# First raw multi-engine kernel: Mamba block plus ternary FFN with post-layernorm, software-pipelined over 16 blocks of 512 tokens

A Trainium2 kernel in raw Bass, reviewed for correctness before it was run.

## The reference

~~~python
import numpy as np
import jax
import jax.numpy as jnp
def _softmax(x, axis=-1):
    return jax.nn.softmax(x, axis=axis)
def _gelu(x):
    return jax.nn.gelu(x, approximate=True)
def _silu(x):
    return jax.nn.silu(x)
def _sigmoid(x):
    return jax.nn.sigmoid(x)
def _layernorm(x, axis=-1, eps=1e-05):
    m = jnp.mean(x, axis=axis, keepdims=True)
    v = jnp.var(x, axis=axis, keepdims=True)
    return (x - m) / jnp.sqrt(v + eps)
def _scatter_add(tgt, idx, src, axis=0):
    return tgt.at[idx].add(src)
def _segment_sum(src, seg, n):
    return jax.ops.segment_sum(src, seg, n)
kernel_name = 'mk_seq_postln_d1_jaxref_r8_59e7ca'
def setup_inputs(seed: int=0):
    np.random.seed(seed)
    _w = jnp.asarray
    def _L0_attn_setup():
        import jax, jax.numpy as jnp
        import numpy as np
        D_MODEL = 128
        D_STATE = 16
        D_CONV = 4
        EXPAND = 2
        D_INNER = D_MODEL * EXPAND
        def _forward(x, W_in, conv_w, conv_b, W_x, A_log, D_param, W_dt, b_dt, W_out):
            B, L, _ = x.shape
            xz = x @ W_in.T
            x_ssm, z = jnp.split(xz, 2, axis=-1)
            xc = jnp.transpose(x_ssm, (0, 2, 1))
            xc = jax.lax.conv_general_dilated(xc, conv_w, window_strides=(1,), padding=[(D_CONV - 1, 0)], feature_group_count=D_INNER, dimension_numbers=('NCH', 'OIH', 'NCH'))
            xc = xc + conv_b[None, :, None]
            x_ssm = jax.nn.silu(jnp.transpose(xc, (0, 2, 1)))
            proj = x_ssm @ W_x.T
            B_ssm = proj[..., :D_STATE]
            C_ssm = proj[..., D_STATE:2 * D_STATE]
            dt = jax.nn.softplus(proj[..., -1:] * W_dt[:, 0] + b_dt)
            A = -jnp.exp(A_log)
            def step(h, inp):
                dt_t, Bt, Ct, xt = inp
                dA = jnp.exp(dt_t[..., None] * A)
                h = dA * h + (xt * dt_t)[..., None] * Bt[:, None, :]
                y = jnp.einsum('bdn,bn->bd', h, Ct)
                return (h, y)
            h0 = jnp.zeros((B, D_INNER, D_STATE), x.dtype)
            inputs = (jnp.transpose(dt, (1, 0, 2)), jnp.transpose(B_ssm, (1, 0, 2)), jnp.transpose(C_ssm, (1, 0, 2)), jnp.transpose(x_ssm, (1, 0, 2)))
            _, ys = jax.lax.scan(step, h0, inputs)
            y = jnp.transpose(ys, (1, 0, 2)) + x_ssm * D_param
            y = y * jax.nn.silu(z)
            return y @ W_out.T
        key = jax.random.key(seed)
        ks = jax.random.split(key, 10)
        B, L = (2, 256)
        x = jax.random.normal(ks[0], (B, L, D_MODEL), jnp.float32)
        W_in = jax.random.normal(ks[1], (2 * D_INNER, D_MODEL), jnp.float32) * (1.0 / np.sqrt(D_MODEL))
        conv_w = jax.random.normal(ks[2], (D_INNER, 1, D_CONV), jnp.float32) * (1.0 / np.sqrt(D_CONV))
        conv_b = jax.random.normal(ks[3], (D_INNER,), jnp.float32) * 0.1
        W_x = jax.random.normal(ks[4], (2 * D_STATE + 1, D_INNER), jnp.float32) * (1.0 / np.sqrt(D_INNER))
        A_log = jnp.log(jnp.abs(jax.random.normal(ks[5], (D_INNER, D_STATE), jnp.float32)) + 0.0001)
        D_param = jnp.ones((D_INNER,), jnp.float32)
        W_dt = jax.random.normal(ks[6], (D_INNER, 1), jnp.float32)
        b_dt = jax.random.normal(ks[7], (D_INNER,), jnp.float32) * 0.1
        W_out = jax.random.normal(ks[8], (D_MODEL, D_INNER), jnp.float32) * (1.0 / np.sqrt(D_INNER))
        return {'x': x, 'W_in': W_in, 'conv_w': conv_w, 'conv_b': conv_b, 'W_x': W_x, 'A_log': A_log, 'D_param': D_param, 'W_dt': W_dt, 'b_dt': b_dt, 'W_out': W_out}
    _L0_attn_in = _L0_attn_setup()
    def _L0_ffn_setup():
        import jax, jax.numpy as jnp
        import numpy as np
        D_IN, D_HID = (128, 512)
        def _ternary(key, shape):
            return jax.random.randint(key, shape, -1, 2).astype(jnp.float32)
        def _tlin(x, w, s):
            return jnp.einsum('bsi,oi->bso', x, w) * s
        key = jax.random.key(seed)
        ks = jax.random.split(key, 12)
        inv = lambda fan: 1.0 / np.sqrt(fan).astype(np.float32)
        return {'x': jax.random.normal(ks[0], (4, 256, D_IN), dtype=jnp.float32), 'w1_w': _ternary(ks[1], (D_HID, D_IN)), 'w1_s': jax.random.uniform(ks[2], (D_HID,), dtype=jnp.float32) * inv(D_IN), 'w2_w': _ternary(ks[3], (D_HID, D_IN)), 'w2_s': jax.random.uniform(ks[4], (D_HID,), dtype=jnp.float32) * inv(D_IN), 'h1_w': _ternary(ks[5], (D_HID, D_HID)), 'h1_s': jax.random.uniform(ks[6], (D_HID,), dtype=jnp.float32) * inv(D_HID), 'h2_w': _ternary(ks[7], (D_HID, D_HID)), 'h2_s': jax.random.uniform(ks[8], (D_HID,), dtype=jnp.float32) * inv(D_HID), 'w3_w': _ternary(ks[9], (D_IN, D_HID)), 'w3_s': jax.random.uniform(ks[10], (D_IN,), dtype=jnp.float32) * inv(D_HID)}
    _L0_ffn_in = _L0_ffn_setup()
    _d = {'L0_attn_x': _L0_attn_in['x'], 'L0_attn_W_in': _L0_attn_in['W_in'], 'L0_attn_conv_w': _L0_attn_in['conv_w'], 'L0_attn_conv_b': _L0_attn_in['conv_b'], 'L0_attn_W_x': _L0_attn_in['W_x'], 'L0_attn_A_log': _L0_attn_in['A_log'], 'L0_attn_D_param': _L0_attn_in['D_param'], 'L0_attn_W_dt': _L0_attn_in['W_dt'], 'L0_attn_b_dt': _L0_attn_in['b_dt'], 'L0_attn_W_out': _L0_attn_in['W_out'], 'L0_ffn_w1_w': _L0_ffn_in['w1_w'], 'L0_ffn_w1_s': _L0_ffn_in['w1_s'], 'L0_ffn_w2_w': _L0_ffn_in['w2_w'], 'L0_ffn_w2_s': _L0_ffn_in['w2_s'], 'L0_ffn_h1_w': _L0_ffn_in['h1_w'], 'L0_ffn_h1_s': _L0_ffn_in['h1_s'], 'L0_ffn_h2_w': _L0_ffn_in['h2_w'], 'L0_ffn_h2_s': _L0_ffn_in['h2_s'], 'L0_ffn_w3_w': _L0_ffn_in['w3_w'], 'L0_ffn_w3_s': _L0_ffn_in['w3_s']}
    _x0 = _d['L0_attn_x']
    _d['L0_attn_x'] = jax.random.normal(jax.random.fold_in(jax.random.key(seed), 1), (32, 256, 128), dtype=_x0.dtype)
    del _x0
    return _d
def reference(L0_attn_x, L0_attn_W_in, L0_attn_conv_w, L0_attn_conv_b, L0_attn_W_x, L0_attn_A_log, L0_attn_D_param, L0_attn_W_dt, L0_attn_b_dt, L0_attn_W_out, L0_ffn_w1_w, L0_ffn_w1_s, L0_ffn_w2_w, L0_ffn_w2_s, L0_ffn_h1_w, L0_ffn_h1_s, L0_ffn_h2_w, L0_ffn_h2_s, L0_ffn_w3_w, L0_ffn_w3_s):
    def _L0_attn_ref(x, W_in, conv_w, conv_b, W_x, A_log, D_param, W_dt, b_dt, W_out):
        import jax, jax.numpy as jnp
        import numpy as np
        D_MODEL = 128
        D_STATE = 16
        D_CONV = 4
        EXPAND = 2
        D_INNER = D_MODEL * EXPAND
        def _forward(x, W_in, conv_w, conv_b, W_x, A_log, D_param, W_dt, b_dt, W_out):
            B, L, _ = x.shape
            xz = x @ W_in.T
            x_ssm, z = jnp.split(xz, 2, axis=-1)
            xc = jnp.transpose(x_ssm, (0, 2, 1))
            xc = jax.lax.conv_general_dilated(xc, conv_w, window_strides=(1,), padding=[(D_CONV - 1, 0)], feature_group_count=D_INNER, dimension_numbers=('NCH', 'OIH', 'NCH'))
            xc = xc + conv_b[None, :, None]
            x_ssm = jax.nn.silu(jnp.transpose(xc, (0, 2, 1)))
            proj = x_ssm @ W_x.T
            B_ssm = proj[..., :D_STATE]
            C_ssm = proj[..., D_STATE:2 * D_STATE]
            dt = jax.nn.softplus(proj[..., -1:] * W_dt[:, 0] + b_dt)
            A = -jnp.exp(A_log)
            def step(h, inp):
                dt_t, Bt, Ct, xt = inp
                dA = jnp.exp(dt_t[..., None] * A)
                h = dA * h + (xt * dt_t)[..., None] * Bt[:, None, :]
                y = jnp.einsum('bdn,bn->bd', h, Ct)
                return (h, y)
            h0 = jnp.zeros((B, D_INNER, D_STATE), x.dtype)
            inputs = (jnp.transpose(dt, (1, 0, 2)), jnp.transpose(B_ssm, (1, 0, 2)), jnp.transpose(C_ssm, (1, 0, 2)), jnp.transpose(x_ssm, (1, 0, 2)))
            _, ys = jax.lax.scan(step, h0, inputs)
            y = jnp.transpose(ys, (1, 0, 2)) + x_ssm * D_param
            y = y * jax.nn.silu(z)
            return y @ W_out.T
        return _forward(x, W_in, conv_w, conv_b, W_x, A_log, D_param, W_dt, b_dt, W_out)
    def _L0_ffn_ref(x, w1_w, w1_s, w2_w, w2_s, h1_w, h1_s, h2_w, h2_s, w3_w, w3_s):
        import jax, jax.numpy as jnp
        import numpy as np
        D_IN, D_HID = (128, 512)
        def _ternary(key, shape):
            return jax.random.randint(key, shape, -1, 2).astype(jnp.float32)
        def _tlin(x, w, s):
            return jnp.einsum('bsi,oi->bso', x, w) * s
        h = jax.nn.silu(_tlin(x, w1_w, w1_s)) * _tlin(x, w2_w, w2_s)
        h = jax.nn.gelu(_tlin(h, h1_w, h1_s), approximate=False)
        h = jax.nn.gelu(_tlin(h, h2_w, h2_s), approximate=False)
        return _tlin(h, w3_w, w3_s)
    x = L0_attn_x
    x = _layernorm(x + _L0_attn_ref(x, L0_attn_W_in, L0_attn_conv_w, L0_attn_conv_b, L0_attn_W_x, L0_attn_A_log, L0_attn_D_param, L0_attn_W_dt, L0_attn_b_dt, L0_attn_W_out), axis=-1)
    x = _layernorm(x + _L0_ffn_ref(x, L0_ffn_w1_w, L0_ffn_w1_s, L0_ffn_w2_w, L0_ffn_w2_s, L0_ffn_h1_w, L0_ffn_h1_s, L0_ffn_h2_w, L0_ffn_h2_s, L0_ffn_w3_w, L0_ffn_w3_s), axis=-1)
    return x
_drawn_inputs = setup_inputs
def setup_inputs(seed=0):
    import zlib
    import numpy as np
    out = dict(_drawn_inputs(seed))
    spreads = {'L0_attn_D_param': (1.0, 0.2)}
    factors = {'L0_ffn_w1_w': 8.0,
     'L0_ffn_w1_s': 8.0,
     'L0_ffn_w2_w': 8.0,
     'L0_ffn_w2_s': 8.0,
     'L0_ffn_h1_w': 8.0,
     'L0_ffn_h1_s': 8.0,
     'L0_ffn_h2_w': 8.0,
     'L0_ffn_h2_s': 8.0,
     'L0_ffn_w3_w': 8.0,
     'L0_ffn_w3_s': 8.0}
    for name, (base, spread) in spreads.items():
        noise = np.random.default_rng([zlib.crc32(name.encode()), seed]).standard_normal(out[name].shape)
        drawn = base * np.exp(spread * noise) if base else spread * noise
        out[name] = jnp.asarray(drawn.astype(out[name].dtype))
    for name, factor in factors.items():
        out[name] = (out[name] * factor).astype(out[name].dtype)
    return out
~~~

## The kernel

A first version; none has passed the check yet.

The kernel runs the selective-scan layer and the gated FFN in one program. Each round scans block j while preparing block j+1, finishing the projection and FFN of block j-1, and normalising and storing block j-2. B is broadcast to all partitions through a DRAM scratch, and C and dt by selector matmuls in fp32r with a high/low split. The scan output is summed over the 16 states by accumulating fp32 transposes in PSUM onto an x·D seed. Monotonic semaphores order every hand-off, with the steady state in a `Fori` of two rounds.

~~~python
from contextlib import ExitStack
import numpy as np
import concourse.bass as bass
from concourse import mybir
F32 = mybir.dt.float32
F32R = mybir.dt.float32r
ALU = mybir.AluOpType
ACT = mybir.ActivationFunctionType
P = 128
SEQS, SEQ, DM = 32, 256, 128
DI, NS, TAPS = 256, 16, 4
NC = DI // P
HID = 512
NH = HID // P
TB = 512
NT = TB // P
PER = TB // SEQ
NB = SEQS * SEQ // TB
UNITS = NS * NC
RING = 4
QN = 4
NQ = NS // QN
SELS = NS + 1
LO = 32
BROW = 64
EPS = 1e-5
CW, CB, AL, DP, WD, BD = 0, 4, 5, 21, 22, 23
CHP = 24
def build(nc, xT, xtok, win, wx, chp, wout, w1, w2, h1, h2, w3, scales, w3s, ident_in, sel_in, out):
    with ExitStack() as ctx:
        def sb(name, shape, dt=F32):
            return ctx.enter_context(nc.sbuf_tensor(name, shape, dt))
        def sem(name):
            return ctx.enter_context(nc.semaphore(name))
        win_sb = sb("win_sb", [P, 2 * DI])
        wpr = sb("wpr", [P, NC, P])
        wout_sb = sb("wout_sb", [P, NC, DM])
        w1_sb = sb("w1_sb", [P, HID])
        w2_sb = sb("w2_sb", [P, HID])
        h1_sb = sb("h1_sb", [P, NH, HID])
        h2_sb = sb("h2_sb", [P, NH, HID])
        w3_sb = sb("w3_sb", [P, NH, DM])
        w3s_sb = sb("w3s_sb", [P, DM])
        chp_sb = sb("chp_sb", [P, NC, CHP])
        sc_sb = sb("sc_sb", [P, 4, NH])
        negA = sb("negA", [P, NC, NS])
        ident = sb("ident", [P, P])
        diagD = sb("diagD", [P, NC, P])
        sel = sb("sel", [P, SELS, P], F32R)
        mhalf = sb("mhalf", [P, NT])
        xT_sb = sb("xT_sb", [P, 2, TB])
        xtok_sb = sb("xtok_sb", [P, 2, NT, DM])
        conv = sb("conv", [P, NC, TB])
        xs = sb("xs", [P, 2, NC, TB])
        zs = sb("zs", [P, 2, NT, DI])
        cdt = sb("cdt", [P, 2, TB], F32R)
        brow = sb("brow", [P, TB])
        relu = sb("relu", [P, NC, TB])
        soft = sb("soft", [P, NC, TB])
        dt = sb("dt", [P, 2, NC, TB])
        xdt = sb("xdt", [P, 2, NC, TB])
        bbc = sb("bbc", [P, NS, TB])
        dA = sb("dA", [P, RING, TB])
        ub = sb("ub", [P, RING, TB])
        hb = sb("hb", [P, RING, TB])
        pb = sb("pb", [P, RING, TB])
        gy = sb("gy", [P, NT, DI])
        gT = sb("gT", [P, NC, TB])
        r1 = sb("r1", [P, NT, DM])
        x1 = sb("x1", [P, NT, DM])
        x1T = sb("x1T", [P, TB])
        sg = sb("sg", [P, NH, TB])
        hid = sb("hid", [P, NH, TB])
        g1 = sb("g1", [P, NH, TB])
        g2 = hid
        r2 = sb("r2", [P, NT, DM])
        yo = sb("yo", [P, NT, DM])
        st1, mv1, ve1, rs1 = sb("st1", [P, NT, 6]), sb("mv1", [P, NT, 2]), sb("ve1", [P, NT]), sb("rs1", [P, NT])
        st2, mv2, ve2, rs2 = sb("st2", [P, NT, 6]), sb("mv2", [P, NT, 2]), sb("ve2", [P, NT]), sb("rs2", [P, NT])
        taker = sb("taker", [P, 1])
        bscr = nc.dram_tensor("bscr", [2, NS * TB], F32, kind="Internal").ap()
        G = [ctx.enter_context(nc.psum_tensor(f"G{i}", [P, TB], F32)) for i in range(4)]
        Y = [ctx.enter_context(nc.psum_tensor(f"Y{i}", [P, 2, DI], F32)) for i in range(2)]
        CB_ = [ctx.enter_context(nc.psum_tensor(f"C{i}", [P, TB], F32)) for i in range(2)]
        s_wload, s_selload = sem("s_wload"), sem("s_selload")
        s_zero, s_setup, s_aexp, s_aneg = sem("s_zero"), sem("s_setup"), sem("s_aexp"), sem("s_aneg")
        s_xT = [sem("s_xT0"), sem("s_xT1")]
        s_xtok = [sem("s_xtok0"), sem("s_xtok1")]
        s_ip = sem("s_ip")
        s_conv0 = sem("s_conv0")
        s_tap = sem("s_tap")
        s_xs = sem("s_xs")
        s_z = sem("s_z")
        s_zs = sem("s_zs")
        s_pr = sem("s_pr")
        s_cdt = sem("s_cdt")
        s_brow = sem("s_brow")
        s_bst = sem("s_bst")
        s_bbc = [sem(f"s_bbc{q}") for q in range(NQ)]
        s_dtb = sem("s_dtb")
        s_pre = sem("s_pre")
        s_soft = sem("s_soft")
        s_dt = sem("s_dt")
        s_xdt = sem("s_xdt")
        s_dA = sem("s_dA")
        s_u = sem("s_u")
        s_h = sem("s_h")
        s_cb = sem("s_cb")
        s_p = sem("s_p")
        s_y = sem("s_y")
        s_gy = sem("s_gy")
        s_gt = sem("s_gt")
        s_gts = sem("s_gts")
        s_op = sem("s_op")
        s_r1 = sem("s_r1")
        s_l1 = sem("s_l1")
        s_rs1 = sem("s_rs1")
        s_x1 = sem("s_x1")
        s_x1t = sem("s_x1t")
        s_x1s = sem("s_x1s")
        s_ga, s_sg = sem("s_ga"), sem("s_sg")
        s_up, s_hid = sem("s_up"), sem("s_hid")
        s_h1, s_g1 = sem("s_h1"), sem("s_g1")
        s_h2, s_g2 = sem("s_h2"), sem("s_g2")
        s_w3 = sem("s_w3")
        s_r2 = sem("s_r2")
        s_l2, s_rs2, s_yo = sem("s_l2"), sem("s_rs2"), sem("s_yo")
        s_out = sem("s_out")
        NW = 22
        def halves(x):
            return x.rearrange("p (s t) -> p s t", s=PER)
        def rounds(eng, run):
            run(0, 0, False, True, True, False, False)
            run(1, 1, False, True, True, True, False)
            with eng.Fori(0, (NB - 4) // 2) as i:
                run(i * 2 + 2, 0, False, True, True, True, True)
                run(i * 2 + 3, 1, False, True, True, True, True)
            run(NB - 2, 0, False, True, True, True, True)
            run(NB - 1, 1, True, True, False, True, True)
            run(NB, 0, True, False, False, True, True)
            run(NB + 1, 1, True, False, False, False, True)
        block = ctx.enter_context(nc.Block())
        @block.sync
        def _(sp):
            def load_xT(b, par):
                sp.dma_start(xT_sb[:, par, :], xT[:, bass.ts(b, TB)]).then_inc(s_xT[par], 16)
            def broadcast_B(b, par, first):
                sp.wait_ge(s_brow, b + 1)
                sp.dma_start(bscr[par].rearrange("(n t) -> n t", n=NS), brow[BROW:BROW + NS, :]).then_inc(s_bst, 16)
                sp.wait_ge(s_bst, 16 * b + 16)
                for q in range(NQ):
                    if not first:
                        sp.wait_ge(s_u, UNITS * (b - 1) + NC * QN * (q + 1))
                    piece = bscr[par:par + 1, q * QN * TB:(q + 1) * QN * TB]
                    sp.dma_start(bbc[:, q * QN:(q + 1) * QN, :].rearrange("p n t -> p (n t)"),
                                 piece.to_broadcast([P, QN * TB])).then_inc(s_bbc[q], 16)
            sp.dma_start(win_sb[:], win).then_inc(s_wload, 16)
            load_xT(0, 0)
            sp.dma_start(chp_sb[:], chp).then_inc(s_wload, 16)
            load_xT(1, 1)
            sp.dma_start(ident[:], ident_in).then_inc(s_wload, 16)
            sp.dma_start(bbc[:, 0:5, :].rearrange("p n t -> p (n t)")[:, 0:SELS * P],
                         sel_in).then_inc(s_selload, 16)
            sp.wait_ge(s_zero, 2)
            for c in range(NC):
                rows = wx[c * P:(c + 1) * P, :]
                for at, lo, hi in ((0, NS, 2 * NS + 1), (LO, NS, 2 * NS + 1), (BROW, 0, NS)):
                    sp.dma_start(wpr[:, c, at:at + hi - lo], rows[:, lo:hi]).then_inc(s_wload, 16)
            sp.dma_start(wout_sb[:], wout.rearrange("(c p) m -> p c m", p=P)).then_inc(s_wload, 16)
            sp.dma_start(w1_sb[:], w1).then_inc(s_wload, 16)
            sp.dma_start(w2_sb[:], w2).then_inc(s_wload, 16)
            for k in range(2):
                sl = slice(k * NH // 2, (k + 1) * NH // 2)
                sp.dma_start(h1_sb[:, sl, :], h1.rearrange("(c p) m -> p c m", p=P)[:, sl, :]).then_inc(s_wload, 16)
                sp.dma_start(h2_sb[:, sl, :], h2.rearrange("(c p) m -> p c m", p=P)[:, sl, :]).then_inc(s_wload, 16)
            for k in range(NH):
                sp.dma_start(w3_sb[:, k, :], w3[k * P:(k + 1) * P, :]).then_inc(s_wload, 16)
            sp.dma_start(w3s_sb[:], w3s.to_broadcast([P, DM])).then_inc(s_wload, 16)
            sp.dma_start(sc_sb[:], scales).then_inc(s_wload, 16)
            sp.wait_ge(s_setup, 2)
            broadcast_B(0, 0, True)
            def run(j, par, last, scan, front, back, tail):
                if scan and front and not (isinstance(j, int) and j + 2 >= NB):
                    sp.wait_ge(s_z, 2 * j + 2)
                    load_xT(j + 2, par)
                if scan:
                    if back and not (isinstance(j, int) and j < 2):
                        sp.wait_ge(s_r1, j - 1)
                    sp.dma_start(xtok_sb[:, par, :, :],
                                 xtok[bass.ts(j, TB), :].rearrange("(t p) m -> p t m", p=P)).then_inc(s_xtok[par], 16)
                if tail:
                    sp.wait_ge(s_yo, j - 1)
                    sp.dma_start(out[bass.ts(j - 2, TB), :].rearrange("(t p) m -> p t m", p=P),
                                 yo[:]).then_inc(s_out, 16)
                if front:
                    broadcast_B(j + 1, 1 - par, False)
            rounds(sp, run)
            sp.wait_ge(s_out, 16 * NB)
        @block.gpsimd
        def _(pool):
            def dt_and_xdt(b, par):
                for c in range(NC):
                    pool.wait_ge(s_soft, 2 * b + 2)
                    pool.wait_ge(s_pre, 4 * b + 4)
                    nc.gpsimd.tensor_tensor(dt[:, par, c, :], relu[:, c, :], soft[:, c, :], ALU.add).then_inc(s_dt, 1)
                for c in range(NC):
                    pool.wait_ge(s_dt, 2 * b + 1 + c)
                    pool.wait_ge(s_xs, 2 * b + 1 + c)
                    nc.gpsimd.tensor_tensor(xdt[:, par, c, :], dt[:, par, c, :], xs[:, par, c, :],
                                            ALU.mult).then_inc(s_xdt, 1)
            def input_term(b, par, u, first):
                n, c = divmod(u, NC)
                if n == 0:
                    pool.wait_ge(s_xdt, 2 * b + 1 + c)
                if n % QN == 0 and c == 0:
                    pool.wait_ge(s_bbc[n // QN], 16 * b + 16)
                if u >= RING or not first:
                    pool.wait_ge(s_h, UNITS * b + u - RING + 1)
                nc.gpsimd.tensor_tensor(ub[:, u % RING, :], xdt[:, par, c, :], bbc[:, n, :], ALU.mult).then_inc(s_u, 1)
            nc.gpsimd.memset(mhalf[:], -0.5).then_inc(s_zero, 1)
            nc.gpsimd.memset(wpr[:].rearrange("p c n -> p (c n)"), 0.0).then_inc(s_zero, 1)
            dt_and_xdt(0, 0)
            input_term(0, 0, 0, True)
            input_term(0, 0, 1, True)
            def run(j, par, last, scan, front, back, tail):
                first = isinstance(j, int) and j == 0
                for u in range(UNITS):
                    if u + 2 < UNITS and scan:
                        input_term(j, par, u + 2, first)
                    if u + 2 >= UNITS and front:
                        input_term(j + 1, 1 - par, u + 2 - UNITS, False)
                    if u == 3 and tail:
                        pool.wait_ge(s_l2, 3 * (j - 2) + 3)
                        nc.gpsimd.tensor_tensor(rs2[:], ve2[:], mhalf[:], ALU.pow).then_inc(s_rs2, 1)
                    if u == 6 and back:
                        pool.wait_ge(s_l1, 3 * (j - 1) + 3)
                        nc.gpsimd.tensor_tensor(rs1[:], ve1[:], mhalf[:], ALU.pow).then_inc(s_rs1, 1)
                    if u == 19 and front:
                        dt_and_xdt(j + 1, 1 - par)
            rounds(pool, run)
        @block.scalar
        def _(act):
            def decay(b, par, u, first):
                n, c = divmod(u, NC)
                if n == 0:
                    act.wait_ge(s_dt, 2 * b + 1 + c)
                if u >= RING or not first:
                    act.wait_ge(s_h, UNITS * b + u - RING + 1)
                nc.scalar.activation(halves(dA[:, u % RING, :])[:, :, 1:SEQ],
                                     halves(dt[:, par, c, :])[:, :, 1:SEQ], ACT.Exp,
                                     scale=negA[:, c, n:n + 1]).then_inc(s_dA, 1)
            def conv_first(b):
                for c in range(NC):
                    act.wait_ge(s_ip, 2 * b + 1 + c)
                    nc.scalar.activation(conv[:, c, :], G[2 + c][:], ACT.Identity,
                                         bias=chp_sb[:, c, CB:CB + 1],
                                         scale=chp_sb[:, c, CW + TAPS - 1:CW + TAPS]).then_inc(s_conv0, 1)
            def silu_front(b, par):
                for c in range(NC):
                    act.wait_ge(s_tap, 6 * b + 5 + c)
                    nc.scalar.activation(xs[:, par, c, :], conv[:, c, :], ACT.Silu).then_inc(s_xs, 1)
                for i in range(2):
                    act.wait_ge(s_z, 2 * b + 1 + i)
                    nc.scalar.activation(zs[:, par, 2 * i:2 * i + 2, :].rearrange("p t d -> p (t d)"), G[i][:],
                                         ACT.Silu).then_inc(s_zs, 1)
            def copy_B(b, first):
                act.wait_ge(s_pr, b + 1)
                if not first:
                    act.wait_ge(s_bst, 16 * b)
                nc.scalar.activation(brow[BROW:BROW + NS, :], G[2][BROW:BROW + NS, :], ACT.Copy).then_inc(s_brow, 1)
            def softplus_pre(b):
                act.wait_ge(s_dtb, b + 1)
                if not (isinstance(b, int) and b == 0):
                    act.wait_ge(s_dt, 2 * b)
                for c in range(NC):
                    for f, o in ((ACT.Abs, soft), (ACT.Relu, relu)):
                        nc.scalar.activation(o[:, c, :], G[2][:], f, bias=chp_sb[:, c, BD:BD + 1],
                                             scale=chp_sb[:, c, WD:WD + 1]).then_inc(s_pre, 1)
            def softplus_ln(b):
                v = soft[:].rearrange("p c t -> p (c t)")
                act.wait_ge(s_pre, 4 * b + 4)
                nc.scalar.activation(v, v, ACT.Exp, scale=-1.0).then_inc(s_soft, 1)
                act.wait_ge(s_soft, 2 * b + 1)
                nc.scalar.activation(v, v, ACT.Ln, bias=1.0).then_inc(s_soft, 1)
            act.wait_ge(s_wload, 16 * NW)
            for c in range(NC):
                nc.scalar.activation(negA[:, c, :], chp_sb[:, c, AL:AL + NS], ACT.Exp).then_inc(s_aexp, 1)
            act.wait_ge(s_aexp, NC)
            nc.scalar.mul(negA[:].rearrange("p c n -> p (c n)"),
                          negA[:].rearrange("p c n -> p (c n)"), -1.0).then_inc(s_aneg, 1)
            conv_first(0)
            silu_front(0, 0)
            copy_B(0, True)
            softplus_pre(0)
            softplus_ln(0)
            act.wait_ge(s_aneg, 1)
            act.wait_ge(s_setup, 1)
            for u in range(3):
                decay(0, 0, u, True)
            def run(j, par, last, scan, front, back, tail):
                first = isinstance(j, int) and j == 0
                F, A = j - 1, j + 1
                for u in range(UNITS):
                    if u + 3 < UNITS and scan:
                        decay(j, par, u + 3, first)
                    if u + 3 >= UNITS and front:
                        decay(A, 1 - par, u + 3 - UNITS, False)
                    if u == 1 and front:
                        conv_first(A)
                    if u == 2 and back:
                        for c in range(NC):
                            act.wait_ge(s_gt, 2 * F + 1 + c)
                            nc.scalar.activation(gT[:, c, :], G[c][:], ACT.Copy).then_inc(s_gts, 1)
                    if u == 8 and back:
                        act.wait_ge(s_x1t, F + 1)
                        nc.scalar.activation(x1T[:], G[3][:], ACT.Copy).then_inc(s_x1s, 1)
                    if u == 10:
                        if front:
                            silu_front(A, 1 - par)
                        if back:
                            for m in range(NH):
                                act.wait_ge(s_ga, 4 * F + 1 + m)
                                nc.scalar.activation(sg[:, m, :], G[(m + 2) % 4][:], ACT.Silu,
                                                     scale=sc_sb[:, 0, m:m + 1]).then_inc(s_sg, 1)
                    if u == 13 and front:
                        copy_B(A, False)
                    if u == 16 and front:
                        softplus_pre(A)
                    if u == 17 and front:
                        softplus_ln(A)
                    if u == 21 and back:
                        for m in range(NH):
                            act.wait_ge(s_h1, 4 * F + 1 + m)
                            nc.scalar.activation(g1[:, m, :], G[m][:], ACT.Gelu,
                                                 scale=sc_sb[:, 2, m:m + 1]).then_inc(s_g1, 1)
                    if u == 29 and back:
                        for m in range(NH):
                            act.wait_ge(s_h2, 4 * F + 1 + m)
                            nc.scalar.activation(g2[:, m, :], G[m][:], ACT.Gelu,
                                                 scale=sc_sb[:, 3, m:m + 1]).then_inc(s_g2, 1)
            rounds(act, run)
        @block.vector
        def _(dve):
            def taps(b, step):
                for c in range(NC):
                    s = step + 1
                    k = TAPS - 1 - s
                    if step == 0:
                        dve.wait_ge(s_conv0, 2 * b + 1 + c)
                    else:
                        dve.wait_ge(s_tap, 6 * b + 2 * step - 1 + c)
                    acc = halves(conv[:, c, :])[:, :, s:SEQ]
                    nc.vector.scalar_tensor_tensor(out=acc, in0=halves(G[2 + c][:])[:, :, 0:SEQ - s],
                                                   scalar=chp_sb[:, c, CW + k:CW + k + 1], in1=acc,
                                                   op0=ALU.mult, op1=ALU.add).then_inc(s_tap, 1)
            def split(b, par):
                dve.wait_ge(s_pr, b + 1)
                nc.vector.tensor_copy(cdt[0:2 * LO, par, :], G[2][0:2 * LO, :]).then_inc(s_cdt, 1)
                dve.wait_ge(s_cdt, 2 * b + 1)
                low = cdt[LO:2 * LO, par, :]
                nc.vector.tensor_tensor(low, G[2][LO:2 * LO, :], low.bitcast(F32), ALU.subtract).then_inc(s_cdt, 1)
            def stats(r, st, mv, ve, s_r, s_l, b):
                dve.wait_ge(s_r, b + 1)
                for t in range(NT):
                    last = nc.vector.bn_stats(st[:, t, :], r[:, t, :])
                last.then_inc(s_l, 1)
                dve.wait_ge(s_l, 3 * b + 1)
                nc.vector.memset(taker[:], 0.0)
                for t in range(NT):
                    last = nc.vector.bn_aggr(mv[:, t, :], st[:, t, :])
                last.then_inc(s_l, 1)
                dve.wait_ge(s_l, 3 * b + 2)
                nc.vector.tensor_scalar(ve[:], mv[:, :, 1], EPS, None, ALU.add).then_inc(s_l, 1)
            def normalise(o, r, mv, rs, s_rs, s_o, b):
                dve.wait_ge(s_rs, b + 1)
                for t in range(NT):
                    last = nc.vector.tensor_scalar(o[:, t, :], r[:, t, :], mv[:, t, 0:1], rs[:, t:t + 1],
                                                   ALU.subtract, ALU.mult)
                last.then_inc(s_o, 1)
            nc.vector.memset(dA[:].rearrange("p r t -> p (r t)"), 0.0)
            nc.vector.memset(cdt[:].bitcast(F32), 0.0).then_inc(s_setup, 1)
            dve.wait_ge(s_selload, 16)
            nc.vector.tensor_copy(sel[:].rearrange("p n m -> p (n m)"),
                                  bbc[:, 0:5, :].rearrange("p n t -> p (n t)")[:, 0:SELS * P]).then_inc(s_setup, 1)
            dve.wait_ge(s_wload, 16 * NW)
            for c in range(NC):
                nc.vector.tensor_scalar(diagD[:, c, :], ident[:], chp_sb[:, c, DP:DP + 1], None,
                                        ALU.mult).then_inc(s_setup, 1)
            for k in range(NH):
                nc.vector.tensor_tensor(w3_sb[:, k, :], w3_sb[:, k, :], w3s_sb[:], ALU.mult).then_inc(s_setup, 1)
            for step in range(3):
                taps(0, step)
            split(0, 0)
            def run(j, par, last, scan, front, back, tail):
                first = isinstance(j, int) and j == 0
                F, A, T = j - 1, j + 1, j - 2
                for u in range(UNITS + 1):
                    if u < UNITS and scan:
                        dve.wait_ge(s_dA, UNITS * j + u + 1)
                        dve.wait_ge(s_u, UNITS * j + u + 1)
                        nc.vector.tensor_tensor_scan(hb[:, u % RING, :], dA[:, u % RING, :], ub[:, u % RING, :],
                                                     0.0, ALU.mult, ALU.add).then_inc(s_h, 1)
                    if u >= 1 and scan:
                        v = u - 1
                        n, c = divmod(v, NC)
                        dve.wait_ge(s_h, UNITS * j + v + 1)
                        if c == 0:
                            dve.wait_ge(s_cb, NS * j + n + 1)
                        if v >= RING or not first:
                            dve.wait_ge(s_y, UNITS * j + v - RING + 1)
                        nc.vector.tensor_tensor(pb[:, v % RING, :], hb[:, v % RING, :], CB_[n % 2][:],
                                                ALU.mult).then_inc(s_p, 1)
                    if u == 0 and tail:
                        dve.wait_ge(s_w3, T + 1)
                        nc.vector.tensor_tensor(r2[:].rearrange("p t m -> p (t m)"), G[0][:],
                                                x1[:].rearrange("p t m -> p (t m)"), ALU.add).then_inc(s_r2, 1)
                    if u == 1 and back:
                        dve.wait_ge(s_y, UNITS * j)
                        for i in range(2):
                            nc.vector.tensor_tensor(gy[:, 2 * i:2 * i + 2, :], Y[i][:],
                                                    zs[:, 1 - par, 2 * i:2 * i + 2, :], ALU.mult).then_inc(s_gy, 1)
                    if u == 2 and tail:
                        stats(r2, st2, mv2, ve2, s_r2, s_l2, T)
                    if front and 2 <= u < 5:
                        taps(A, u - 2)
                    if u == 4 and tail:
                        if not (isinstance(T, int) and T == 0):
                            dve.wait_ge(s_out, 16 * T)
                        normalise(yo, r2, mv2, rs2, s_rs2, s_yo, T)
                    if u == 5 and back:
                        dve.wait_ge(s_op, F + 1)
                        dve.wait_ge(s_xtok[1 - par], (F - (1 - par)) * 8 + 16)
                        nc.vector.tensor_tensor(r1[:].rearrange("p t m -> p (t m)"), G[2][:],
                                                xtok_sb[:, 1 - par, :, :].rearrange("p t m -> p (t m)"),
                                                ALU.add).then_inc(s_r1, 1)
                        stats(r1, st1, mv1, ve1, s_r1, s_l1, F)
                    if u == 7 and back:
                        normalise(x1, r1, mv1, rs1, s_rs1, s_x1, F)
                    if u == 13 and front:
                        split(A, 1 - par)
                    if 14 <= u < 18 and back:
                        m = u - 14
                        dve.wait_ge(s_up, 4 * F + 1 + m)
                        dve.wait_ge(s_sg, 4 * F + 1 + m)
                        nc.vector.scalar_tensor_tensor(out=hid[:, m, :], in0=G[(3, 0, 1, 3)[m]][:],
                                                       scalar=sc_sb[:, 1, m:m + 1], in1=sg[:, m, :],
                                                       op0=ALU.mult, op1=ALU.mult).then_inc(s_hid, 1)
            rounds(dve, run)
        @block.tensor
        def _(pe):
            def token_tile(x, t):
                return x[:, t * P:(t + 1) * P]
            def in_proj(b, par):
                pe.wait_ge(s_xT[par], (b - par) * 8 + 16)
                for c in range(NC):
                    nc.tensor.matmul(G[2 + c][:], win_sb[:, c * P:(c + 1) * P], xT_sb[:, par, :],
                                     start=True, stop=True).then_inc(s_ip, 1)
            def z_proj(b, par, free):
                for i in range(2):
                    free(i)
                    for t in range(2):
                        last = nc.tensor.matmul(G[i][:, t * DI:(t + 1) * DI],
                                                token_tile(xT_sb[:, par, :], 2 * i + t), win_sb[:, DI:2 * DI],
                                                start=(t == 0), stop=True, skip_group_check=True)
                    last.then_inc(s_z, 1)
            def bcdt_proj(b, par):
                for c in range(NC):
                    pe.wait_ge(s_xs, 2 * b + 1 + c)
                    last = nc.tensor.matmul(G[2][:], wpr[:, c, :], xs[:, par, c, :], start=(c == 0), stop=(c == NC - 1))
                last.then_inc(s_pr, 1)
            def dt_broadcast(b, par):
                pe.wait_ge(s_cdt, 2 * b + 2)
                pe.wait_ge(s_brow, b + 1)
                nc.tensor.matmul(G[2][:], sel[:, NS, :], cdt[:, par, :], start=True, stop=True).then_inc(s_dtb, 1)
            def c_broadcast(b, par, n, first):
                if n >= 2 or not first:
                    pe.wait_ge(s_p, UNITS * b + NC * (n - 1))
                nc.tensor.matmul(CB_[n % 2][:], sel[:, n, :], cdt[:, par, :], start=True, stop=True).then_inc(s_cb, 1)
            def ffn_rows(bank, w, m, ks, x):
                for k in ks:
                    last = nc.tensor.matmul(bank[:], w[:, k, m * P:(m + 1) * P], x[:, k, :],
                                            start=(k == 0), stop=(k == NH - 1))
                return last
            pe.wait_ge(s_wload, 16 * NW)
            in_proj(0, 0)
            z_proj(0, 0, lambda i: None)
            pe.wait_ge(s_tap, 5)
            bcdt_proj(0, 0)
            pe.wait_ge(s_setup, 4 + NH)
            dt_broadcast(0, 0)
            c_broadcast(0, 0, 0, True)
            def run(j, par, last_, scan, front, back, tail):
                first = isinstance(j, int) and j == 0
                F, A, T = j - 1, j + 1, j - 2
                for u in range(UNITS + 2):
                    if u == 1:
                        if back:
                            if tail:
                                pe.wait_ge(s_r2, T + 1)
                                pe.wait_ge(s_g2, 4 * T + 2)
                            else:
                                pe.wait_ge(s_zs, 2 * j + 2)
                            for c in range(NC):
                                for t in range(NT):
                                    pe.wait_ge(s_gy, 2 * F + 1 + t // 2)
                                    last = nc.tensor.transpose(token_tile(G[c], t),
                                                               gy[:, t, c * P:(c + 1) * P], ident[:])
                                last.then_inc(s_gt, 1)
                        if scan:
                            for i in range(2):
                                for t in range(2):
                                    for c in range(NC):
                                        nc.tensor.matmul(Y[i][:, t, c * P:(c + 1) * P],
                                                         token_tile(xs[:, par, c, :], 2 * i + t), diagD[:, c, :],
                                                         start=(t == 0 and c == 0), stop=False, skip_group_check=True)
                    if u >= 2 and scan:
                        v = u - 2
                        c = v % NC
                        pe.wait_ge(s_p, UNITS * j + v + 1)
                        for t in range(NT):
                            last = nc.tensor.matmul(Y[t // 2][:, t % 2, c * P:(c + 1) * P],
                                                    token_tile(pb[:, v % RING, :], t), ident[:], is_transpose=True,
                                                    start=False, stop=(v >= UNITS - NC), skip_group_check=True)
                        last.then_inc(s_y, 1)
                    if u % 2 == 1 and u < UNITS - 1 and scan:
                        c_broadcast(j, par, (u + 1) // 2, first)
                    if u == UNITS - 1 and front:
                        c_broadcast(A, 1 - par, 0, False)
                    if u == 0 and front:
                        if tail:
                            pe.wait_ge(s_g2, 4 * T + 4)
                        else:
                            pe.wait_ge(s_pre, 4 * j + 4)
                            pe.wait_ge(s_tap, 6 * j + 6)
                        in_proj(A, 1 - par)
                    if u == 3 and back:
                        if front:
                            pe.wait_ge(s_tap, 6 * A + 5)
                        else:
                            pe.wait_ge(s_g2, 4 * T + 3)
                        pe.wait_ge(s_gts, 2 * F + 2)
                        for t in range(NT):
                            for c in range(NC):
                                last = nc.tensor.matmul(token_tile(G[2], t), token_tile(gT[:, c, :], t),
                                                        wout_sb[:, c, :], start=(t == 0 and c == 0),
                                                        stop=(c == NC - 1), skip_group_check=True)
                        last.then_inc(s_op, 1)
                    if u == 4 and front:
                        if back:
                            z_proj(A, 1 - par, lambda i: None)
                        else:
                            z_proj(A, 1 - par, lambda i: pe.wait_ge(s_zs, 2 * j + 2))
                    if u == 7 and back:
                        if front:
                            pe.wait_ge(s_tap, 6 * A + 6)
                        else:
                            pe.wait_ge(s_g2, 4 * T + 4)
                        pe.wait_ge(s_x1, F + 1)
                        for t in range(NT):
                            last = nc.tensor.transpose(token_tile(G[3], t), x1[:, t, :], ident[:])
                        last.then_inc(s_x1t, 1)
                    if u in (8, 10) and back:
                        if u == 8:
                            pe.wait_ge(s_r1, F + 1)
                            pe.wait_ge(s_x1s, F + 1)
                        for m in (0, 1) if u == 8 else (2, 3):
                            if m >= 2 and front:
                                pe.wait_ge(s_zs, 2 * A + m - 1)
                            nc.tensor.matmul(G[(m + 2) % 4][:], w1_sb[:, m * P:(m + 1) * P], x1T[:],
                                             start=True, stop=True).then_inc(s_ga, 1)
                    if u == 12 and front:
                        if back:
                            pe.wait_ge(s_sg, 4 * F + 1)
                        else:
                            pe.wait_ge(s_tap, 6 * A + 5)
                        bcdt_proj(A, 1 - par)
                    if u in (12, 13, 14) and back:
                        for m in ((0,), (1, 2), (3,))[u - 12]:
                            if m < 3:
                                pe.wait_ge(s_sg, 4 * F + 2 + m)
                            else:
                                pe.wait_ge(s_hid, 4 * F + 1)
                            nc.tensor.matmul(G[(3, 0, 1, 3)[m]][:], w2_sb[:, m * P:(m + 1) * P], x1T[:],
                                             start=True, stop=True).then_inc(s_up, 1)
                    if u == 15 and front:
                        dt_broadcast(A, 1 - par)
                    if 15 <= u < 23 and back:
                        m, part = divmod(u - 15, 2)
                        if u == 15:
                            pe.wait_ge(s_hid, 4 * F + 4)
                        if m == 2 and part == 0 and front:
                            pe.wait_ge(s_pre, 4 * A + 4)
                        last = ffn_rows(G[m], h1_sb, m, range(2 * part, 2 * part + 2), hid)
                        if part == 1:
                            last.then_inc(s_h1, 1)
                    if 23 <= u < 31 and back:
                        m, part = divmod(u - 23, 2)
                        for k in range(2 * part, 2 * part + 2):
                            pe.wait_ge(s_g1, 4 * F + 1 + max(k, m))
                            last = ffn_rows(G[m], h2_sb, m, (k,), g1)
                        if part == 1:
                            last.then_inc(s_h2, 1)
                    if u == 31 and back:
                        for k in range(NH):
                            pe.wait_ge(s_g2, 4 * F + 1 + k)
                            for t in range(NT):
                                last = nc.tensor.matmul(token_tile(G[0], t), token_tile(g2[:, k, :], t),
                                                        w3_sb[:, k, :], start=(k == 0 and t == 0),
                                                        stop=(k == NH - 1), skip_group_check=True)
                        last.then_inc(s_w3, 1)
            rounds(pe, run)
def kernel(L0_attn_x, L0_attn_W_in, L0_attn_conv_w, L0_attn_conv_b, L0_attn_W_x, L0_attn_A_log, L0_attn_D_param,
           L0_attn_W_dt, L0_attn_b_dt, L0_attn_W_out, L0_ffn_w1_w, L0_ffn_w1_s, L0_ffn_w2_w, L0_ffn_w2_s,
           L0_ffn_h1_w, L0_ffn_h1_s, L0_ffn_h2_w, L0_ffn_h2_s, L0_ffn_w3_w, L0_ffn_w3_s):
    import concourse.bacc as _bacc
    from concourse.bass_utils import run_bass_kernel_spmd as _run
    def arr(a):
        return np.asarray(a)
    def chan(a, k):
        return arr(a).reshape(NC, P, k).transpose(1, 0, 2)
    x = arr(L0_attn_x).reshape(SEQS * SEQ, DM)
    chp = np.concatenate([chan(L0_attn_conv_w, TAPS), chan(L0_attn_conv_b, 1), chan(L0_attn_A_log, NS),
                          chan(L0_attn_D_param, 1), chan(L0_attn_W_dt, 1), chan(L0_attn_b_dt, 1)], axis=2)
    scales = np.stack([arr(s).reshape(NH, P).T for s in (L0_ffn_w1_s, L0_ffn_w2_s, L0_ffn_h1_s, L0_ffn_h2_s)], axis=1)
    sel = np.zeros((P, SELS, P), np.float32)
    for n in range(SELS):
        sel[n, n, :] = 1.0
        sel[LO + n, n, :] = 1.0
    ins = {
        "xT": x.T, "xtok": x, "win": arr(L0_attn_W_in).T, "wx": arr(L0_attn_W_x).T, "chp": chp,
        "wout": arr(L0_attn_W_out).T, "w1": arr(L0_ffn_w1_w).T, "w2": arr(L0_ffn_w2_w).T,
        "h1": arr(L0_ffn_h1_w).T, "h2": arr(L0_ffn_h2_w).T, "w3": arr(L0_ffn_w3_w).T, "scales": scales,
        "w3s": arr(L0_ffn_w3_s).reshape(1, DM), "ident_in": np.eye(P, dtype=np.float32),
        "sel_in": sel.reshape(P, SELS * P),
    }
    nc = _bacc.Bacc("TRN2", target_bir_lowering=False, num_devices=1)
    arrays, args = {}, {}
    for name, a in ins.items():
        arrays[f"{name}_d"] = np.ascontiguousarray(a)
        args[name] = nc.dram_tensor(f"{name}_d", list(a.shape), mybir.dt.from_np(arrays[f"{name}_d"].dtype),
                                    kind="ExternalInput").ap()
    args["out"] = nc.dram_tensor("out_d", [SEQS * SEQ, DM], F32, kind="ExternalOutput").ap()
    build(nc, **args)
    r = _run(nc, [arrays], core_ids=[0])
    return r.results[0]["out_d"].reshape(SEQS, SEQ, DM)
~~~

## The check

The check is the build for the chip, then a run in the instruction-level simulator with its race detector on. The run must end, and the outputs must be finite and agree with the reference within bounds. The ways it can end:

A. it passes
B. a data race: two accesses to the same memory (SBUF, PSUM or DRAM) that nothing orders, a PSUM bank conflict among them
C. a semaphore race: a wait that different increments can meet, or an increment or clear that is not ordered with a wait and can change what the wait sees
D. deadlock or hang: instructions wait on each other for ever, whether the build finds the cycle, the simulator stops, or the run times out
E. NaN or inf turns up in an output or on the way
F. wrong values: finite, but they differ from the reference by more than the check allows
G. a read of memory that was never written or still holds another tile's data, or an access out of bounds
H. the build refuses the kernel: no space, an operand or instruction that the hardware rules do not allow, or a check of the builder such as low-precision accumulation
I. the chip stops the program with an error

## The review, before the run

**Space.** The SBUF tensors add up to about 206,000 bytes per partition, against roughly 208 KiB usable. G, Y and C take exactly eight PSUM banks. `NW = 22` matches 3 + 6 + 1 + 2 + 4 + 4 + 2 loads.

**G banks, in PE order within a round.**
- G2/G3: `in_proj` waits `s_g2 >= 4T+4`, or `s_pre` and `s_tap` in rounds 0 and 1.
- G2: `out_proj` waits `6A+5` taps, which is the last read of c=0. Gate m=0 waits `s_r1`, and `bcdt_proj` waits `s_sg >= 4F+1`. `dt_broadcast` waits both `s_cdt` and `s_brow`, and h1 m=2 waits `s_pre >= 4A+4`.
- G3: the x1 transpose waits `6A+6`, gate m=1 waits `s_x1s`, up m=0 waits `4F+2`, and up m=3 waits the first `s_hid`.
- G0/G1: the gy transposes wait `s_r2` and `s_g2`. `z_proj` follows the `s_gts` wait, gate m=2,3 wait `s_zs`, and h1 waits `s_hid >= 4F+4`.
- `w3` into G0 waits `s_g2`. The front-less rounds 15 and 16 have their own waits.

**Simultaneous reads of G2.** `split` (DVE, partitions 0–63) and `copy_B` (ACT, 64–79) are unordered. They lie in different quadrants, which the Trainium skill ("PSUM — Partial Sum Buffer") measures as clean.

**Rings.** dA and ub wait `s_h >= 32b+u-3`, pb waits `s_y` for v-4, and `c_broadcast` waits `32b+2(n-1)`. For n=0 of the next block that is 32b-2, so state 14 has been consumed. hb is reused in DVE order.

**Double buffers and aliases.**
- `zs[1-par]` is rewritten at ACT u=10, after `s_gt`, which implies gy has been read.
- `g2 = hid`: DVE passes `s_w3` at u=0 before writing hid at u=14, and ACT waits `s_h2` before overwriting it.
- xT is guarded by `s_z`, xtok by `s_r1`, yo by `s_out`, and bbc by `s_u` per quarter. The next-but-one `bscr` write follows the `s_u` waits, which imply the earlier broadcast reads landed.

**Deadlock.** The tightest point is PE u=15 waiting for hid m=3 at DVE u=17. DVE u=17 needs `c_broadcast` n=8, issued at PE u=15 before that wait; `s_y` through v=12 (PE u=14); and dA 17 (ACT u=14). `dt_broadcast` also precedes the wait, so ACT u=16 is free. ACT u=29 needs PE u=30, which needs only DVE u=29. DVE u=13 needs PE u=12, which rests on ACT u=10, and that needs DVE only through u=9. SP waits `s_yo` from DVE u=4 before it broadcasts B. No cycle was found.

**Semaphores.** Each has one producer stream. The DMA semaphores carry one transfer at a time, except `s_wload`, which is awaited only at its full total of 352.

**Uninitialised data.** wpr is zeroed before its loads, so G2 is defined on all rows. cdt rows 64–127 are zeroed. dA columns 0 and 256 stay zero and reset the scan per sequence.

**Numerics.** Tap order k=3-s matches the causal convolution. Softplus is relu plus ln(1+exp(-|x|)). The duplicate rows at 32–48 carry the fp32r residual, so C and dt keep nearly full precision. FFN values reach about 1e6–1e7, well inside fp32. w3s is folded into w3.

**Least trusted.** Two places rest on tool behaviour:
- `is_transpose=True, start=False` must add into Y. The same skill page says 1- and 2-byte transposes never add and that an fp32 transpose sets the written bits, which fits accumulation without stating it outright. If it overwrote, only state 15 would survive.
- `nc.vector.memset(cdt[:].bitcast(F32), 0.0)` writes part of an fp32r matmul operand through an fp32 view, which a builder check on unrounded operands could refuse.

Pool `ALU.pow` with a tensor exponent is a smaller question of the same kind.

Chances: A 57%, B 8%, C 2%, D 4%, E 2%, F 8%, G 2%, H 15%, I 2%.

Forecast: A

## The result

The version passed the check.

## Why

The version built, ended, and gave finite values within bounds with the race detector on. No run with a part left out is shown. The reasons below are read from the code, and every broken variant named here is not run.

**The Y accumulation.** The seed matmul uses `start=(t == 0 and c == 0)`, so only the first write in each Y bank clears the bank's bits. The other seed columns then find clear bits and overwrite. Each later transpose uses `is_transpose=True` with `start=False` and must add. Had the simulator overwritten instead, the x·D seed and states 0 to 14 would be gone, and the correct output argues against that. A start flag on every seed matmul would clear the bits of columns already seeded, and the next transpose there would drop the seed. `z_proj`, the output projection and the last FFN product also keep one start per bank; the review did not list this.

**C banks.** `c_broadcast` waits `UNITS * b + NC * (n - 1)`. State n reuses the bank of state n-2, whose last product is number 2(n-1) of the block, so the wait is exact. For n=0 of a later block it is 32b-2, which is state 14 of the block before. The transposes issued earlier on PE have already waited for the same count of `s_p` (unit 2n-3 in the same step, unit 31 of the block before for n=1, or unit 29 for n=0), so a lower number here would not by itself open a race.

**Rings.** The writers of `dA` and `ub` wait `UNITS * b + u - RING + 1` on `s_h`, which is the scan that read the slot four units earlier. `pb` uses the same form on `s_y`. One less in the wait on `s_h` would leave a slot rewritten with no order. For `pb` the `s_cb` wait also covers the reuse, since PE issues that broadcast after the transposes of unit v-4.

**G banks.** In `h2` the wait `4 * F + 1 + max(k, m)` covers two things: k is the input row and m the bank that the Gelu must have read. With k alone, the wait of the first matmul into G1 would name only the first Gelu, but PE has by then waited for all four at k=3 of m=0, so the m part repeats an order already there. Before `dt_broadcast` overwrites G2, PE waits for both readers, `s_cdt` at 2b+2 and `s_brow` at b+1.

**The alias `g2 = hid`.** DVE passes `s_w3` for block T at u=0 and writes `hid` for block F from u=14. ACT waits `s_h2` before it writes `g2`; PE issues h2 after all of h1, so `hid` has been read by then.

**Staging in `bbc`.** The selector is staged in the first 2176 words of `bbc`. SP waits `s_setup >= 2`, which the selector copy raises, before the first B broadcast lands there. The `dA` memset has no increment of its own. It precedes the `cdt` memset on DVE, and ACT waits for that one's increment.

**Scan reset.** The decay writes only columns `1:SEQ` of each half, so columns 0 and 256 keep the zero of the setup memset. Writing the full width would carry state from one sequence into the next.

**Progress.** In the PE order of a round, c_broadcast 8 comes before the `s_hid` wait of u=15. DVE needs that broadcast for its product at u=17, before the last `hid` product of the same step. With the broadcast after the wait, each engine would wait for the other.

The build also accepted the two doubtful forms: the fp32 view used to zero `cdt`, and `ALU.pow` on Pool. The evidence does not settle how close the values came to the bounds, which are not printed.

## On a chip

The Trainium skill's page "PSUM — Partial Sum Buffer" measures that an fp32 transpose sets the written bits and that reads in different quadrants of one bank run clean, but it does not state outright that an fp32 transpose adds, on which Y rests. The run does not cover the accuracy of the activation tables, of fp32r or of Pool's `pow` on a chip, nor the kernel's timing.

## The review in hindsight

The forecast was right. What decided it was counting each wait against the last reader of the same slot or bank, such as `c_broadcast` at 32b-2, and following the u=15 to u=17 chain across PE, DVE and ACT. The two places it trusted least were questions of tool behaviour that the printed code could not close, and both held.

It has real gaps. It did not go through the start flags of the groups that share one G bank (`z_proj`, the output projection and the last FFN product). It also passed over the selector staged in `bbc` and the `dA` memset that has no increment of its own. All three are safe by lines in the code, but the review does not show it. The remark that ACT u=29 "needs PE u=30, which needs only DVE u=29" leaves out the `s_g1` waits, which ACT had met at u=21.

## What to carry to other kernels

In a hand-synchronised pipeline, write each reuse wait as the number of the last reader of that slot or bank, and check it again at the block boundary, where the index wraps. Where one matmul both consumes an operand and overwrites a bank, the waits its engine has passed by then must cover both, in one number such as `max(k, m)` or in an earlier wait. Where several accumulation groups are open at once in a PSUM bank, allow one start flag per bank and 32-partition quadrant, on the first matmul issued there, and keep the groups on disjoint columns.
